# A change to a kernel

A Trainium2 kernel in raw Bass. Each change is traced through the code before it is run; then its result is given, and at the end why.

## The inputs

From the reference program:

~~~python
kernel_name = 'mk_seq_preln_d1_jaxref_r4_172ec9'
_drawn_inputs = setup_inputs
def setup_inputs(seed: int=0):
    np.random.seed(seed)
    _w = jnp.asarray
    def _L0_attn_setup():
        import jax, jax.numpy as jnp
        import numpy as np
        NUM_HEADS = 16
        key = jax.random.key(seed)
        ks = jax.random.split(key, 5)
        B, N, C = (4, 512, 256)
        s = 0.02
        return {'x': jax.random.normal(ks[0], (B, N, C), jnp.float32), 'w_qkv': jax.random.normal(ks[1], (C, 3 * C), jnp.float32) * s, 'b_qkv': jnp.zeros((3 * C,), jnp.float32), 'w_proj': jax.random.normal(ks[2], (C, C), jnp.float32) * s, 'b_proj': jnp.zeros((C,), jnp.float32)}
    _L0_attn_in = _L0_attn_setup()
    def _L0_ffn_setup():
        import jax, jax.numpy as jnp
        import numpy as np
        B, S, H = (4, 512, 256)
        E, K = (8, 2)
        I_R, I_S = (4 * H, 8 * H)
        CAP_FACTOR = 1.25
        SCALE = 1.0
        key = jax.random.key(seed)
        ks = jax.random.split(key, 9)
        std = 0.02
        return {'x': jax.random.normal(ks[0], (B, S, H), jnp.float32), 'router_w': std * jax.random.normal(ks[1], (E, H), jnp.float32), 'rg': std * jax.random.normal(ks[2], (E, H, I_R), jnp.float32), 'ru': std * jax.random.normal(ks[3], (E, H, I_R), jnp.float32), 'rd': std * jax.random.normal(ks[4], (E, I_R, H), jnp.float32), 'sg': std * jax.random.normal(ks[5], (H, I_S), jnp.float32), 'su': std * jax.random.normal(ks[6], (H, I_S), jnp.float32), 'sd': std * jax.random.normal(ks[7], (I_S, H), jnp.float32)}
    _L0_ffn_in = _L0_ffn_setup()
    _d = {'L0_attn_x': _L0_attn_in['x'], 'L0_attn_w_qkv': _L0_attn_in['w_qkv'], 'L0_attn_b_qkv': _L0_attn_in['b_qkv'], 'L0_attn_w_proj': _L0_attn_in['w_proj'], 'L0_attn_b_proj': _L0_attn_in['b_proj'], 'L0_ffn_router_w': _L0_ffn_in['router_w'], 'L0_ffn_rg': _L0_ffn_in['rg'], 'L0_ffn_ru': _L0_ffn_in['ru'], 'L0_ffn_rd': _L0_ffn_in['rd'], 'L0_ffn_sg': _L0_ffn_in['sg'], 'L0_ffn_su': _L0_ffn_in['su'], 'L0_ffn_sd': _L0_ffn_in['sd']}
    _x0 = _d['L0_attn_x']
    _d['L0_attn_x'] = jax.random.normal(jax.random.fold_in(jax.random.key(seed), 1), (8, 512, 256), dtype=_x0.dtype)
    del _x0
    return _d
def setup_inputs(seed=0):
    import zlib
    import numpy as np
    out = dict(_drawn_inputs(seed))
    spreads = {'L0_attn_b_qkv': (0.0, 0.1), 'L0_attn_b_proj': (0.0, 0.1)}
    factors = {'L0_attn_w_qkv': 8.0,
     'L0_ffn_router_w': 3.384,
     'L0_ffn_rg': 3.016,
     'L0_ffn_ru': 2.978,
     'L0_ffn_rd': 2.975}
    for name, (base, spread) in spreads.items():
        noise = np.random.default_rng([zlib.crc32(name.encode()), seed]).standard_normal(out[name].shape)
        drawn = base * np.exp(spread * noise) if base else spread * noise
        out[name] = jnp.asarray(drawn.astype(out[name].dtype))
    for name, factor in factors.items():
        out[name] = (out[name] * factor).astype(out[name].dtype)
    return out
~~~

## The kernel

This version passes the check below. Parts that the changes do not touch are left out, as marked.

~~~python
from contextlib import ExitStack
import concourse.bass as bass
from concourse import mybir
F32 = mybir.dt.float32
F32R = mybir.dt.float32r
BF16 = mybir.dt.bfloat16
U32 = mybir.dt.uint32
ALU = mybir.AluOpType
ACT = mybir.ActivationFunctionType
AX = mybir.AxisListType
P = 128
NB, SEQ, C = 8, 512, 256
NH, HD = 16, 16
CT = C // P
TT = SEQ // P
KT = SEQ // P
GRP = 4
NG = NH // GRP
PAIRS = NH // 2
NE, IR, IS = 8, 4 * C, 8 * C
TOKENS = NB * SEQ
CAP = int(1.25 * TOKENS / NE)
SLOTS = NE * CAP
LN_EPS = 1e-5
RMS_EPS = 1.1920928955078125e-07
SCALE = HD ** -0.5
# ... lines 27 to 33 stand in the diff
PIECE = 3 * CT * IR // PIECES
def piece_parts(n):
    parts, at, end = [], n * PIECE, (n + 1) * PIECE
    while at < end:
        k, off = divmod(at, CT * IR)
        m = min(end - at, CT * IR - off)
        parts.append((k, slice(off, off + m)))
        at += m
    return parts
PARTS_BEFORE = [sum(len(piece_parts(m)) for m in range(n)) for n in range(PIECES + 1)]
PARTS = PARTS_BEFORE[PIECES]
def count(eng, value):
    return max(value, 0) if isinstance(value, int) else eng.to_reg(value)
def counts(eng, *values):
    return [count(eng, v) for v in values]
def flat(tensor):
    return tensor[:].rearrange("p a b -> p (a b)")
def one_batch(view, n):
    return view[n] if isinstance(n, int) else view[bass.ds(n, 1)].rearrange("b p t c -> (b p) t c")
class Reader:
    def __init__(self):
        self.sem, self.value = None, 0
    def is_(self, sem, value):
        self.sem, self.value = sem, value
def attention_block(nc, x, w_qkv, b_qkv, w_proj, b_proj, router_w, sg, su, sd,
                    x1_dram, x2t_dram, slots_dram, rows_dram, recip_dram, keep):
    with ExitStack() as ctx:
# ... lines 61 to 67 left out
        before = sb("before", [P, P], BF16)
# ... lines 69 to 77 left out
        q_st = keep["w_hi"][0][0][:].rearrange("p (h n) -> p h n", n=SEQ), keep["w_hi"][0][1][:].rearrange("p (h n) -> p h n", n=SEQ)
# ... lines 79 to 83 left out
        wp = sb("wp", [P, NG, C])
# ... lines 85 to 93 left out
        v_aug = sb("v_aug", [P, KT, NH, 2 * HD])
        mx = sb("mx", [P, 2, 2 * TT])
        mt_hi = sb("mt_hi", [2 * TT, 2, P], F32R)
        mt_lo = sb("mt_lo", [2 * TT, 2, P], F32R)
        probs = sb("probs", [P, 2, GRP, KT, SEQ])
        o_sb = sb("o_sb", [P, 2, SEQ])
        den = sb("den", [P, HD])
        rden = sb("rden", [P, HD])
        r_wide = sb("r_wide", [P, SEQ])
        heads = sb("heads", [P, NG, SEQ])
# ... lines 104 to 166 left out
        mt_split = sem("mt_split")
        max_loaded = [sem(f"max_loaded{n}") for n in range(2)]
# ... lines 169 to 171 left out
        o_copied = sem("o_copied")
        den_loaded = sem("den_loaded")
        den_inverted = sem("den_inverted")
        recip_stored = sem("recip_stored")
# ... lines 176 to 208 left out
        def _(sp):
            sp.dma_start(xs, xv[0]).then_inc(x_loaded, DMA)
            sp.dma_start(wq_raw, w_qkv.rearrange("(c p) n -> p c n", p=P)).then_inc(wq_loaded, DMA)
            for m in range(4):
                first = (m % 2) * C + (m // 2) * P
                for j in range(2):
                    sp.dma_start(bias_qk[j:P:2, m:m + 1],
                                 b_qkv[first:first + P].rearrange("(r j d a) -> j r d a", j=2, d=HD, a=1)[j]
                                 ).then_inc(bias_loaded, DMA)
            for t in range(2):
                sp.dma_start(bias_v[:, t, :], b_qkv[2 * C:3 * C].partition_broadcast(P)).then_inc(bias_loaded, DMA)
            sp.dma_start(rw_raw[:], router_w).then_inc(rw_loaded, DMA)
            sp.wait_ge(wp_zeroed, 1)
            wpv = w_proj.rearrange("(g j d) n -> j d g n", g=NG, j=GRP)
            for j in range(GRP):
                sp.dma_start(wp[32 * j:32 * j + HD, :, :], wpv[j]).then_inc(wp_loaded, DMA)
            sp.dma_start(wp[HD:HD + 1, 0, :], b_proj.rearrange("(a n) -> a n", a=1)).then_inc(wp_loaded, DMA)
            def load_pair(i, c):
                n, cc = i + c // PAIRS, c % PAIRS
                tile, row, half, ring = cc // 4, 32 * (cc % 4), (c % 4) // 2, 2 * (c % 2)
                tile_split, old_waited, old_used = counts(
                    sp, 4 * n + 2 * (tile + 1), 8 * (PAIRS * i + c) - 15, 8 * (PAIRS * i + c) - 24)
                sp.wait_ge(qk_split, tile_split)
                sp.wait_ge(s_max_ready, old_waited)
                sp.wait_ge(s_exp_ready, old_used)
                for r, q_part, k_part in ((0, qk_hi, qk_hi), (1, qk_hi, qk_lo), (2, qk_lo, qk_hi)):
# ... lines 235 to 250 stand in the diff
            def load_recip(i, g):
                stored, used = counts(sp, DMA * (NG * i + g + 1), NG * i + g)
                sp.wait_ge(recip_stored, stored)
                sp.wait_ge(heads_done, used)
                sp.dma_start(r_wide[:], recip_dram[g % 2].rearrange("j (a n) -> j a n", a=1).to_broadcast([GRP, 32, SEQ])
                             ).then_inc(recip_loaded, DMA)
            def store_x1(n):
                sp.wait_ge(x1_done, count(sp, 2 * n + 2))
                sp.dma_start(one_batch(x1v, n), xr[:]).then_inc(x1_stored, DMA)
            def load_xr(n):
                read, stored = counts(sp, n, DMA * n)
                sp.wait_ge(ln2_done, read)
                sp.wait_ge(x1_stored, stored)
                sp.dma_start(xr[:], one_batch(xv, n)).then_inc(xr_loaded, DMA)
            def store_x2t(n):
                sp.wait_ge(x2t_copied, count(sp, CT * (n + 1)))
                sp.dma_start(x2tv[:, :, bass.ds(n * SEQ, SEQ)], x2t[:]).then_inc(x2t_stored, DMA)
            def load_x(n):
                sp.wait_ge(ln1_done, count(sp, n))
                sp.dma_start(xs, one_batch(xv, n)).then_inc(x_loaded, DMA)
# ... lines 271 to 288 stand in the diff
                        store_x1(i - 1)
                    if s == 12 and not first:
                        store_x2t(i - 1)
                    if s == 14:
                        load_xr(i)
            load_x(1)
# ... lines 295 to 301 stand in the diff
            body(NB - 2, False, False, False)
            body(NB - 1, False, True, False)
            sp.wait_ge(v_copied, NG * NB)
            sp.wait_ge(xt_ready, CT * NB)
            sp.wait_ge(rows_zeroed, DMA * ZERO_STORES)
            for dst, src in zip(keep["raw"][0], (sg.rearrange("(c p) n -> p c n", p=P)[:, :, 0:IR],
                                                 su.rearrange("(c p) n -> p c n", p=P)[:, :, 0:IR],
# ... lines 309 to 315 stand in the diff
            store_x2t(NB - 1)
            sp.wait_ge(x1_stored, DMA * NB)
            sp.wait_ge(x2t_stored, DMA * NB)
        @block.gpsimd
        def _(pool):
            pool.memset(ident[:], 0.0).then_inc(consts_made, 1)
            pool.memset(before[:], 0.0).then_inc(consts_made, 1)
            pool.memset(zeros, 0.0).then_inc(consts_made, 1)
            pool.memset(ones[:], 1.0).then_inc(consts_made, 1)
            pool.memset(minus_half[:], -0.5).then_inc(consts_made, 1)
            pool.iota(expert_no[:], pattern=[[0, TT], [1, NE]], base=0, channel_multiplier=0,
                      allow_small_or_imprecise_dtypes=True).then_inc(consts_made, 1)
            pool.iota(rank[:], pattern=[[0, TT], [-1, NE]], base=NE, channel_multiplier=0,
                      allow_small_or_imprecise_dtypes=True).then_inc(consts_made, 1)
            pool.wait_ge(consts_made, 7)
            pool.affine_select(out=ident[:], in_=ident[:], compare_op=ALU.not_equal, fill=1.0, base=0,
                               pattern=[[-1, P]], channel_multiplier=1).then_inc(consts_made, 1)
            pool.affine_select(out=before[:], in_=before[:], compare_op=ALU.is_ge, fill=1.0, base=0,
                               pattern=[[-1, P]], channel_multiplier=1).then_inc(consts_made, 1)
            zv = slots_dram.rearrange("(n p r) c -> n p (r c)", p=P, r=4)
            for n in range(ZERO_STORES - 1):
                pool.dma_start(zv[n], zeros).then_inc(rows_zeroed, DMA)
# ... lines 338 to 344 left out
            def rms_of(n):
                made, summed = counts(pool, 9, TT * (n + 1))
# ... lines 347 to 351 left out
            def normalise_heads(i, g):
                loaded, projected = counts(pool, DMA * (NG * i + g + 1), 2 * (i + g // NG))
                pool.wait_ge(recip_loaded, loaded)
                pool.wait_ge(proj_ready, projected)
                pool.tensor_tensor(heads[:, g % NG, :], o_sb[:, g % 2, :], r_wide[:], ALU.mult).then_inc(heads_done, 1)
            def dispatch(n):
                if isinstance(n, int) and n == 0:
                    pool.wait_ge(rows_zeroed, DMA * ZERO_STORES)
                made, known = counts(pool, 9, n + 1)
# ... lines 361 to 367 left out
            def body(i, first, last):
                for g in range(NG):
                    if g == 0 and not last:
# ... lines 371 to 392 left out
        def _(act):
            act.wait_ge(wq_loaded, DMA)
            for c in range(CT):
                for part in range(2):
                    src = wq_raw[:, c, part * C:(part + 1) * C].rearrange("p (r j d) -> p r d j", j=2, d=HD)
                    dst = wq_hi[:, c, part * C:(part + 1) * C].rearrange("p (r d j) -> p r d j", j=2, d=HD)
                    act.activation(dst, src, ACT.Copy).then_inc(wq_hi_done, 1)
                act.activation(wq_hi[:, c, 2 * C:], wq_raw[:, c, 2 * C:], ACT.Copy).then_inc(wq_hi_done, 1)
            def xt_hi_part(n, c):
                act.wait_ge(xt_ready, count(act, CT * n + c + 1))
                act.activation(xt_hi[:, c, :], m_ps[:], ACT.Copy).then_inc(xt_hi_done, 1)
            def qk_hi_part(n, m):
                ready, left = counts(act, 4 * n + m + 1, 8 * (PAIRS * (n - 1) + 4 * (m // 2) + 3) + 1)
                act.wait_ge(qk_ready, ready)
                act.wait_ge(s_max_ready, left)
                act.activation(qk_hi[:, m, :], m_ps[:], ACT.Identity, bias=bias_qk[:, m:m + 1]).then_inc(qk_hi_done, 1)
            def mt_hi_part(i, c):
                ready, used = counts(act, PAIRS * i + c + 1, 8 * (PAIRS * i + c) - 15)
                act.wait_ge(mt_ready, ready)
                act.wait_ge(s_exp_ready, used)
                act.activation(mt_hi[:, c % 2, :], m_ps[0:2 * TT, 0:P], ACT.Copy).then_inc(mt_hi_done, 1)
            def exps(i, s, k):
                g = s // GRP
                ready, used = counts(act, KT * (NH * i + s) + k + 1, NG * i + g - 1)
                act.wait_ge(s_exp_ready, ready)
                act.wait_ge(pv_done, used)
                act.activation(probs[:, g % 2, s % GRP, k, :], s_exp[k % 2][:], ACT.Exp,
                               scale=SCALE).then_inc(exp_done, 1)
            def copy_o(i, g):
                ready, used = counts(act, NG * i + g + 1, NG * i + g - 1)
# ... lines 423 to 428 stand in the diff
                act.wait_ge(ms_done, read)
                for t in range(TT):
                    act.activation(sq[:], xn2[:, t, :], ACT.Square, accum_out=ssq[:, t:t + 1]).then_inc(ssq_done, 1)
                    act.wait_ge(ssq_done, count(act, TT * n + t + 1))
            def x2t_part(n, c):
                ready, stored, used = counts(act, CT * n + c + 1, DMA * n, n)
                act.wait_ge(x2t_ready, ready)
                act.wait_ge(x2t_stored, stored)
                act.wait_ge(logits_ready, used)
                act.activation(x2t[:, c, :], m_ps[:], ACT.Copy).then_inc(x2t_copied, 1)
            def copy_logits(n):
                act.wait_ge(logits_ready, count(act, n + 1))
                act.activation(lgt[:], m_ps[:, 0:P], ACT.Copy).then_inc(lgt_copied, 1)
            def gap_exp(n):
                act.wait_ge(gap_known, count(act, n + 1))
                act.activation(gap[:, 1, :], gap[:, 0, :], ACT.Exp).then_inc(gap_exp_done, 1)
# ... lines 445 to 456 stand in the diff
                        if s in XT_SLOTS:
                            xt_hi_part(i + 1, XT_SLOTS.index(s))
                        if s in QK_SLOTS:
                            qk_hi_part(i + 1, QK_SLOTS.index(s))
                    if not first:
                        if s == 10:
                            x2t_part(i - 1, 0)
                        if s == 11:
                            copy_logits(i - 1)
# ... lines 466 to 471 stand in the diff
            xt_hi_part(0, 0)
            xt_hi_part(0, 1)
            act.wait_ge(bias_loaded, DMA * 10)
# ... lines 475 to 486 stand in the diff
                for k, cols in piece_parts(n):
                    act.activation(keep["w_hi"][0][k][:, cols], flat(keep["raw"][0][k])[:, cols],
                                   ACT.Copy).then_inc(keep["w_hi_done"], 1)
            squares(NB - 1)
            x2t_part(NB - 1, 0)
            x2t_part(NB - 1, 1)
            copy_logits(NB - 1)
            gap_exp(NB - 1)
        @block.vector
        def _(dve):
            dve.memset(wp[:], 0.0).then_inc(wp_zeroed, 1)
            dve.memset(rwt[:], 0.0).then_inc(dve_consts, 1)
            for h in range(2):
                dve.memset(q_st[h][0:96, :, :].bitcast(F32), 0.0).then_inc(dve_consts, 1)
                dve.memset(k_st[h][0:96, :, :].bitcast(F32), -1.0).then_inc(dve_consts, 1)
            dve.memset(v_aug[:], 1.0).then_inc(dve_consts, 1)
            dve.memset(base[:], 0.0).then_inc(dve_consts, 1)
            def ln_stats(n, src, st, mv, steps, stats):
                for t in range(TT):
                    dve.bn_stats(st[:, t, :], src[:, t, :]).then_inc(steps, 1)
                made, known = counts(dve, 7, 2 * TT * n + TT)
                dve.wait_ge(dve_consts, made)
# ... lines 509 to 531 left out
            def v_part(n, t):
                ready, copied = counts(dve, 2 * n + t + 1, NG * n)
                dve.wait_ge(v_ready, ready)
                dve.wait_ge(v_copied, copied)
                dve.tensor_tensor(v_new[:, 2 * t:2 * t + 2, :], m_ps[:].rearrange("p (t c) -> p t c", t=2),
                                  bias_v[:], ALU.add).then_inc(v_biased, 1)
            def v_copy(n, g):
                biased, used = counts(dve, 2 * n + 2, NG * n + g - 3)
                dve.wait_ge(v_biased, biased)
                dve.wait_ge(pv_done, used)
                dve.tensor_copy(v_aug[:, :, GRP * g:GRP * g + GRP, 0:HD],
                                v_new[:, :, 64 * g:64 * g + 64].rearrange("p t (h d) -> p t h d", h=GRP)
                                ).then_inc(v_copied, 1)
            def row_max(i, s, q):
                dve.wait_ge(s_max_ready, count(dve, TT * (NH * i + s) + q + 1))
                dve.tensor_reduce(mx[:, (s // 2) % 2, TT * (s % 2) + q:TT * (s % 2) + q + 1], s_max[q][:],
                                  AX.X, ALU.max).then_inc(max_done, 1)
            def mt_lo_part(i, c):
                dve.wait_ge(mt_hi_done, count(dve, PAIRS * i + c + 1))
                dve.tensor_tensor(mt_lo[:, c % 2, :], m_ps[0:2 * TT, 0:P], mt_hi[:, c % 2, :].bitcast(F32),
                                  ALU.subtract).then_inc(mt_split, 1)
            def invert_den(i, g):
                loaded, stored = counts(dve, DMA * (NG * i + g + 1), DMA * (NG * i + g))
                dve.wait_ge(den_loaded, loaded)
                dve.wait_ge(recip_stored, stored)
                dve.reciprocal(rden[:], den[:]).then_inc(den_inverted, 1)
            def add_x(n, t):
                ready, loaded = counts(dve, 2 * n + t + 1, DMA * (n + 1))
                dve.wait_ge(proj_ready, ready)
                dve.wait_ge(xr_loaded, loaded)
                part = xr[:, 2 * t:2 * t + 2, :]
                dve.tensor_tensor(part, m_ps[:].rearrange("p (t c) -> p t c", t=2), part, ALU.add).then_inc(x1_done, 1)
# ... lines 564 to 566 left out
            def ln2_b(n):
                ready, sent = counts(dve, n + 1, DMA * 2 * TT * n)
# ... lines 569 to 580 left out
            def read_logits(n):
                ready, known = counts(dve, n + 1, n + 1)
                dve.wait_ge(lg_ready, ready)
                dve.wait_ge(rms_done, known)
                dve.tensor_tensor(lg[:], m_ps[:, 0:P].rearrange("p (t e) -> p t e", t=TT)[:, :, 0:NE],
                                  over_experts(rrms[:]), ALU.mult).then_inc(logits_read, 1)
# ... lines 587 to 610 left out
            def read_positions(n):
                done = SLOT_STEPS * n
                dve.wait_ge(pos_ready, count(dve, n + 1))
                for t in range(TT):
                    dve.tensor_tensor(pos[:, t, :], m_ps[:, NE * t:NE * t + NE], base[:], ALU.add).then_inc(slot_steps, 1)
                    dve.tensor_tensor(base[:], base[:], m_ps[:, NE * (TT + t):NE * (TT + t) + NE],
                                      ALU.add).then_inc(slot_steps, 1)
                    done = done + 2
                    dve.wait_ge(slot_steps, count(dve, done))
                dve.scalar_tensor_tensor(out=slot_all[:], in0=expert_no[:], scalar=float(CAP), in1=pos[:],
                                         op0=ALU.mult, op1=ALU.add).then_inc(pos_read, 1)
            def number(n):
# ... lines 623 to 639 left out
                sent, last = counts(dve, DMA * 2 * TT * n, done + 7)
                dve.wait_ge(rows_sent, sent)
                dve.wait_ge(slot_steps, last)
                dve.tensor_copy(row_no[:], slot[:]).then_inc(rows_known, 1)
                dve.tensor_copy(keep["row_no"][:, bass.ds(n, 1), :, :].rearrange("p n k t -> p (n k) t"),
                                slot[:]).then_inc(slot_steps, 1)
            def weigh(n):
                done = SLOT_STEPS * n + 2 * TT
                dve.wait_ge(gap_exp_done, count(dve, n + 1))
                dve.tensor_scalar(total[:], gap[:, 1, :], 1.0, None, ALU.add).then_inc(slot_steps, 1)
                dve.wait_ge(slot_steps, count(dve, done + 9))
                dve.reciprocal(share[:, 0, :], total[:]).then_inc(slot_steps, 1)
                dve.wait_ge(slot_steps, count(dve, done + 10))
                dve.tensor_tensor(share[:, 1, :], gap[:, 1, :], share[:, 0, :], ALU.mult).then_inc(slot_steps, 1)
                dve.wait_ge(slot_steps, count(dve, done + 11))
                dve.tensor_tensor(keep["choice_w"][:, bass.ds(n, 1), :, :].rearrange("p n k t -> p (n k) t"),
                                  share[:], place[:], ALU.mult).then_inc(slot_steps, 1)
            SLOT_STEPS = 2 * TT + 12
            def body(i, first, last):
                for s in range(NH):
                    g, j = s // GRP, s % GRP
                    later_max = not (last and s + GRP >= NH)
# ... lines 662 to 672 stand in the diff
                        invert_den(i, g - 2)
                    if not first:
                        if s == 13:
                            choose(i - 1, 1)
                        if s == 15:
                            weigh(i - 1)
                    if later_max:
# ... lines 680 to 685 stand in the diff
                        if s == 5:
                            v_copy(i, 3)
                        if s in PROJ_SLOTS:
                            add_x(i - 1, PROJ_SLOTS.index(s))
                        if s == 8:
                            ln2_a(i - 1)
                        if s == 9:
                            ln2_b(i - 1)
# ... lines 694 to 699 stand in the diff
                            ln1_a(i + 1)
                        if s == 3:
                            ln1_b(i + 1)
                        if s in XT_SLOTS:
                            xt_lo_part(i + 1, XT_SLOTS.index(s))
                        if s in QK_SLOTS:
                            qk_lo_part(i + 1, QK_SLOTS.index(s))
                        if s in V_SLOTS:
                            v_part(i + 1, V_SLOTS.index(s))
            ln1_a(0)
            ln1_b(0)
            for c in range(CT):
                for part in range(2):
                    dve.wait_ge(wq_hi_done, 3 * c + part + 1)
                    src = wq_raw[:, c, part * C:(part + 1) * C].rearrange("p (r j d) -> p r d j", j=2, d=HD)
                    hi = wq_hi[:, c, part * C:(part + 1) * C].rearrange("p (r d j) -> p r d j", j=2, d=HD)
                    lo = wq_lo[:, c, part * C:(part + 1) * C].rearrange("p (r d j) -> p r d j", j=2, d=HD)
                    dve.tensor_tensor(lo, src, hi.bitcast(F32), ALU.subtract).then_inc(wq_lo_done, 1)
                dve.wait_ge(wq_hi_done, 3 * c + 3)
                dve.tensor_tensor(wq_lo[:, c, 2 * C:], wq_raw[:, c, 2 * C:], wq_hi[:, c, 2 * C:].bitcast(F32),
                                  ALU.subtract).then_inc(wq_lo_done, 1)
            dve.wait_ge(rwt_ready, 1)
# ... lines 722 to 727 left out
            v_part(0, 0)
            v_part(0, 1)
            dve.wait_ge(dve_consts, 7)
            for g in range(NG):
                v_copy(0, g)
            for s in range(GRP):
# ... lines 734 to 743 left out
            for n in range(PIECES):
                for m, (k, cols) in enumerate(piece_parts(n)):
# ... lines 746 to 752 left out
            read_logits(NB - 1)
            choose(NB - 1, 0)
            choose(NB - 1, 1)
            read_positions(NB - 1)
# ... lines 757 to 759 left out
        def _(pe):
            bank = Reader()
            def front_xt(n, c):
                ready, emptied = counts(pe, n + 1, bank.value)
# ... lines 764 to 769 left out
            def front_qk(n, m):
                split, emptied = counts(pe, CT * n + CT, bank.value)
# ... lines 772 to 776 left out
                for k, (w, xp) in enumerate(parts):
# ... lines 778 to 780 left out
            def front_v(n, h):
                pe.wait_ge(bank.sem, count(pe, bank.value))
                for t in (2 * h, 2 * h + 1):
                    out = m_ps[:, C * (t % 2):C * (t % 2) + C]
                    parts = [(xp[:, c, P * t:P * t + P], w[:, c, 2 * C:]) for c in range(CT)
                             for xp, w in ((xt_hi, wq_hi), (xt_hi, wq_lo), (xt_lo, wq_hi))]
                    for k, (xp, w) in enumerate(parts):
                        ins = pe.matmul(out, xp, w, start=(k == 0), stop=(k == len(parts) - 1))
                ins.then_inc(v_ready, 1)
                bank.is_(v_biased, 2 * n + h + 1)
            def scores_max(i, s, q):
                reduced, loaded = counts(pe, TT * (NH * i + s) + q - 3,
                                         6 * DMA * ((PAIRS // 2) * i + s // 4 + 1))
# ... lines 794 to 796 left out
                half, ring = (s // 4) % 2, s % 4
                pe.matmul(s_max[q][:], q_st[half][0:ROWS_MAX, ring, P * q:P * q + P],
                          k_st[half][0:ROWS_MAX, ring, :], start=True, stop=True).then_inc(s_max_ready, 1)
            def scores_exp(i, s, k):
                read, loaded = counts(pe, KT * (NH * i + s) + k - 1, 2 * DMA * ((PAIRS // 2) * i + s // 4 + 1))
                if k == 0 and s % 2 == 0:
                    pe.wait_ge(max_loaded[(s // 2) % 2], loaded)
                pe.wait_ge(exp_done, read)
                half, ring = (s // 4) % 2, s % 4
                pe.matmul(s_exp[k % 2][:], k_st[half][0:ROWS_EXP, ring, P * k:P * k + P],
                          q_st[half][0:ROWS_EXP, ring, :], start=True, stop=True).then_inc(s_exp_ready, 1)
            def pv(i, g, k):
                if k == 0:
                    probs_made, v_there, emptied = counts(pe, KT * GRP * (NG * i + g + 1), NG * i + g + 1, NG * i + g)
                    pe.wait_ge(exp_done, probs_made)
                    pe.wait_ge(v_copied, v_there)
                    pe.wait_ge(o_copied, emptied)
                for j in range(GRP):
                    ins = pe.matmul(o_ps[32 * j:32 * j + 32, :], v_aug[:, k, (GRP * g + j) % NH, :],
# ... lines 816 to 818 left out
            def max_t(i, c):
                reduced, emptied = counts(pe, 2 * TT * (PAIRS * i + c + 1), bank.value)
# ... lines 821 to 823 left out
                bank.is_(mt_split, PAIRS * i + c + 1)
            def project(n, h):
                normal, emptied = counts(pe, NG * n + NG, bank.value)
                pe.wait_ge(heads_done, normal)
                pe.wait_ge(bank.sem, emptied)
                for t in (2 * h, 2 * h + 1):
                    for g in range(NG):
                        ins = pe.matmul(m_ps[:, C * (t % 2):C * (t % 2) + C], heads[:, g, P * t:P * t + P],
                                        wp[:, g, :], start=(g == 0), stop=(g == NG - 1))
                ins.then_inc(proj_ready, 1)
                bank.is_(x1_done, 2 * n + h + 1)
            def back_xt(n, c):
                normal, emptied = counts(pe, n + 1, bank.value)
# ... lines 837 to 842 left out
            def logits(n):
                copied, emptied = counts(pe, CT * n + CT, bank.value)
                pe.wait_ge(x2t_copied, copied)
                pe.wait_ge(bank.sem, emptied)
                for c in range(CT):
                    for t in range(TT):
                        ins = pe.matmul(m_ps[32 * t:32 * t + 32, 0:P], rwt[:, c, :], x2t[:, c, P * t:P * t + P],
                                        start=(c == 0), stop=(c == CT - 1))
                ins.then_inc(logits_ready, 1)
            def logits_t(n):
                pe.wait_ge(lgt_copied, count(pe, n + 1))
                pe.transpose(m_ps[:, 0:P], lgt[:], ident[:]).then_inc(lg_ready, 1)
                bank.is_(logits_read, n + 1)
            def positions(n):
                known, emptied = counts(pe, n + 1, bank.value)
                pe.wait_ge(mask_done, known)
                pe.wait_ge(bank.sem, emptied)
                pe.matmul(m_ps[:, 0:TT * NE], before[:], mask[:], start=True, stop=True)
                pe.matmul(m_ps[:, TT * NE:2 * TT * NE], ones[:], mask[:], start=True, stop=True).then_inc(pos_ready, 1)
                bank.is_(pos_read, n + 1)
            def body(i, first, last):
                for s in range(NH):
                    later_max = not (last and s + GRP >= NH)
                    if not first:
                        if s == 11:
# ... lines 868 to 875 stand in the diff
                        if q == 2:
                            if s % 2 == 0 and not (last and s == 14):
                                max_t(i, s // 2 + 1)
                            if later_max:
                                scores_max(i, s + GRP, 2)
                            if not (first and s < GRP):
                                pv(i, s // GRP - 1, s % GRP)
                            if not last:
                                if s in XT_SLOTS:
                                    front_xt(i + 1, XT_SLOTS.index(s))
                                if s in QK_SLOTS:
                                    front_qk(i + 1, QK_SLOTS.index(s))
# ... lines 888 to 899 stand in the diff
            pe.wait_ge(consts_made, 9)
            pe.wait_ge(rw_loaded, DMA)
            for c in range(CT):
                ins = pe.transpose(m_ps[:, NE * c:NE * c + NE], rw_raw[:, P * c:P * c + P], ident[0:NE, 0:NE])
            ins.then_inc(rwt_ready, 1)
            bank.is_(rwt_copied, 1)
            front_xt(0, 0)
            front_xt(0, 1)
            pe.wait_ge(wq_lo_done, 3 * CT)
            for m in range(4):
                front_qk(0, m)
            front_v(0, 0)
            front_v(0, 1)
            pe.wait_ge(dve_consts, 7)
            for s in range(GRP):
                for q in range(TT):
                    scores_max(0, s, q)
                if s == 1:
                    max_t(0, 0)
            pe.wait_ge(wp_loaded, 5 * DMA)
            body(0, True, False)
            with pe.Fori(1, NB - 1) as i:
# ... lines 922 to 925 left out
            for k in range(KT):
                pv(NB - 1, NG - 1, k)
# ... lines 928 to 933 left out
            positions(NB - 1)
# ... lines 935 to 938 left out
class Tile:
    def __init__(self, kind, index, half=0, odd=0):
        self.kind, self.index, self.half = kind, index, half
        if kind == "first":
            self.no, self.job, self.set, self.cols = index, 0, 0, TILE
        elif kind == "expert":
            self.no, self.job, self.set, self.cols = E0 + 2 * index + half, 1 + index, 1 - odd, SPLIT[half]
        else:
            self.no, self.job, self.set, self.cols = Z0 + index, 1 + NE, (1 + NE) % 2, TILE
        self.rows = self.cols // P
def all_tiles(eng, tile):
    def firsts(n, first, last):
        a, b = Tile("first", 2 * n), Tile("first", 2 * n + 1)
        tile(None if first else Tile("first", 2 * n - 1), a, b, 0, (), None)
        tile(a, b, Tile("expert", 0) if last else Tile("first", 2 * n + 2), 1, range(PIECES) if last else (), 1)
    def experts(n, first, last):
        before = Tile("first", NB - 1) if first else Tile("expert", 2 * n - 1, 1, 1)
        for odd in range(2):
            e = 2 * n + odd
            a, b = Tile("expert", e, 0, odd), Tile("expert", e, 1, odd)
            after = Tile("last", 0) if last and odd else Tile("expert", e + 1, 0, 1 - odd)
# ... lines 960 to 962 left out
    def lasts(n, first, last):
        a, b = Tile("last", 2 * n), Tile("last", 2 * n + 1)
        tile(Tile("expert", NE - 1, 1, 1) if first else Tile("last", 2 * n - 1), a, b, 0, (), None)
        tile(a, b, None if last else Tile("last", 2 * n + 2), 1, (), None)
    for part, turns in ((firsts, NB // 2), (experts, NE // 2), (lasts, NB // 2)):
        part(0, True, False)
        with eng.Fori(1, turns - 1) as n:
            part(n, False, False)
        part(turns - 1, False, True)
def ffn_block(nc, sg, su, sd, rg, ru, rd, x1_dram, x2t_dram, slots_dram, rows_dram, keep, out):
    assert sum(SPLIT) == CAP and NB % 2 == 0 and NE % 2 == 0
    with ExitStack() as ctx:
# ... lines 975 to 1023 left out
        def _(sp):
# ... lines 1025 to 1036 left out
            def slot_rows(t, table):
                first = CAP * t.index + SPLIT[0] * t.half
                return table[bass.ds(first, t.cols), :].rearrange("(t p) c -> p t c", p=P)
            def load_tile(t):
# ... lines 1041 to 1043 left out
                else:
                    sp.dma_start(xt[:], x2tv[:, :, bass.ds(t.index * TILE, TILE)]).then_inc(tile_loaded, DMA)
            def store_tile(t, parity):
                sp.wait_ge(y_done, count(sp, t.no + 1))
                if t.kind == "first":
                    sp.dma_start(one_batch(x1v, t.index), ys[parity][:]).then_inc(y_stored, DMA)
                elif t.kind == "expert":
                    sp.dma_start(slot_rows(t, rows_dram), ys[parity][:, 0:t.rows, :]).then_inc(y_stored, DMA)
                else:
                    sp.dma_start(one_batch(outv, t.index), ys[parity][:]).then_inc(y_stored, DMA)
            def tile(before, t, after, parity, pieces, job):
                if t.kind == "expert" and t.half == 0 and not (isinstance(t.index, int) and t.index + 3 > 1 + NE):
                    load_weights(t.index + 3, t.set)
# ... lines 1057 to 1060 left out
                if t.kind != "expert":
# ... lines 1062 to 1064 left out
                    sp.dma_start(x1[:], one_batch(x1v, t.index)).then_inc(x1_loaded, DMA)
            load_tile(Tile("first", 0))
# ... lines 1067 to 1069 left out
            store_tile(Tile("last", NB - 1), 1)
            sp.wait_ge(y_stored, DMA * END)
        @block.gpsimd
        def _(pool):
            with pool.Fori(0, NB) as n:
                stored, used = counts(pool, DMA * Z0, Z0 + n)
# ... lines 1076 to 1081 left out
                stored, copied = counts(pool, DMA * Z0, 2 * n + 2)
                pool.wait_ge(y_stored, stored)
                pool.wait_ge(picks_copied, copied)
# ... lines 1085 to 1092 left out
        def _(act):
# ... lines 1094 to 1102 left out
            def tile(before, t, after, parity, pieces, job):
                per_step = len(pieces) // FT
                for f in range(FT):
                    no = FT * t.no + f
                    ready, split = counts(act, no + 1, no - 3)
# ... lines 1108 to 1116 left out
                    made, used = counts(act, no + 1, no - 3)
# ... lines 1118 to 1122 left out
            tile_hi_part(Tile("first", 0), 0)
            all_tiles(act, tile)
        @block.vector
        def _(dve):
# ... lines 1127 to 1132 left out
            def finish(t, parity):
                y = y_ps[parity][:, 0:C * t.rows].rearrange("p (t c) -> p t c", c=C)
                summed, stored = counts(dve, FT * (t.no + 1), DMA * (t.no - 1))
# ... lines 1136 to 1139 left out
                elif t.kind == "first":
                    dve.wait_ge(x1_loaded, count(dve, DMA * (t.index + 1)))
                    dve.tensor_tensor(ys[parity][:], y, x1[:], ALU.add).then_inc(y_done, 1)
                else:
                    dve.wait_ge(x1_loaded, count(dve, DMA * (NB + t.index + 1)))
                    dve.tensor_tensor(ys[parity][:], y, x1[:], ALU.add).then_inc(y_read, 1)
                    added, there = counts(dve, t.index + 1, DMA * 2 * TT * (t.index + 1))
                    dve.wait_ge(y_read, added)
                    dve.wait_ge(picked_rows, there)
                    for k in range(2):
# ... lines 1150 to 1157 left out
                        if k == 0:
                            dve.wait_ge(sum_steps, count(dve, SUM_STEPS * t.index + TT))
            def tile(before, t, after, parity, pieces, job):
                per_step = len(pieces) // FT
                for f in range(FT):
# ... lines 1163 to 1166 left out
                    for n in pieces[per_step * f:per_step * (f + 1)]:
                        for m, (k, cols) in enumerate(piece_parts(n)):
# ... lines 1169 to 1178 left out
            tile_lo_part(Tile("first", 0), 0)
            all_tiles(dve, tile)
            finish(Tile("last", NB - 1), 1)
        @block.tensor
        def _(pe):
            def transposes(t, parity):
                loaded, left = counts(pe, DMA * (t.no + 1), t.no - 1)
# ... lines 1186 to 1192 left out
            def gate_up(t, parity, f):
                no = FT * t.no + f
                if f == 0:
                    tile_there, w_there = counts(pe, CT * (t.no + 1), PARTS * (t.job + 1))
# ... lines 1197 to 1199 left out
                for k, ps in ((0, gate[f % 2]), (1, up[f % 2])):
# ... lines 1201 to 1204 left out
                    for m, (w, xp) in enumerate(parts):
                        ins = pe.matmul(ps[:, 0:t.cols], w, xp, start=(m == 0), stop=(m == len(parts) - 1))
                ins.then_inc(gate_up_ready, 1)
            def down(t, parity, f):
                no = FT * t.no + f
                split, left = counts(pe, no + 1, t.no - 1)
# ... lines 1211 to 1214 left out
                for r in range(t.rows):
                    rows = slice(P * r, P * r + P)
                    parts = ((h_hi[f % 4][:, rows], hi), (h_hi[f % 4][:, rows], lo), (h_lo[f % 4][:, rows], hi))
                    for m, (h, w) in enumerate(parts):
# ... lines 1219 to 1232 left out
            for f in (FT - 2, FT - 1):
                down(Tile("last", NB - 1), 1, f)
def program(nc, x, w_qkv, b_qkv, w_proj, b_proj, router_w, rg, ru, rd, sg, su, sd, out):
# ... lines 1236 to 1239 left out
    recip_dram = nc.dram_tensor("recips", [2, GRP, SEQ], F32, kind="Internal").ap()
    with ExitStack() as ctx:
# ... lines 1242 to 1251 left out
        for name in ("raw_loaded", "w_hi_done", "w_split"):
            keep[name] = ctx.enter_context(nc.semaphore(name))
# ... lines 1254 to 1272 left out
~~~

## The check

Each version is built for the chip and then run in the instruction-level simulator with its race detector on. The run must end, and the outputs must be finite and agree with the reference within bounds. A version can fail by a data race, a semaphore race, a deadlock, NaN or inf, wrong values, a read of memory that it has not written, or a refusal by the build. The simulator fills memory that was never written with NaN and refuses most reads of bytes that still belong to an earlier tile. The race detector takes semaphore waits and drains, with what follows from them, as order. Queue order serves between TensorE's matmuls and transposes, except in the row-tile case below; on another engine it does not order a compute instruction's write after an earlier compute instruction's read, whatever the distance. It also counts as data races, when nothing orders them, two engines on one PSUM bank and 32-partition quadrant, reads included; two matmuls from different row tiles of one tiling mode into one bank and quadrant; and two Pool instructions in which different Q7 cores both read or both write the same 16 partitions, the cores being counted from each operand's start partition. A wait on an engine's compute instruction covers its earlier compute instructions. Most reads of SBUF or PSUM bytes last written under another tensor's name are refused, padding included.

## Change 1, to the kernel above

~~~diff
--- before.py
+++ after.py
@@ -27,7 +27,7 @@
 ROWS_MAX = 65
 ROWS_EXP = ROWS_MAX + 2
 FT = IR // P
-XT_SLOTS, QK_SLOTS, V_SLOTS, PROJ_SLOTS = (4, 5), (6, 9, 12, 15), (13, 14), (7, 8)
+XT_SLOTS, QK_SLOTS, V_SLOTS, PROJ_SLOTS = (4, 5), (6, 9, 12, 15), (13, NH), (7, 8)
 ZERO_STORES = SLOTS // P // 4 + 1
 DMA = 16
 PIECES = 2 * FT
@@ -235,16 +235,6 @@
                     for to, part, m in ((q_st, q_part, 2 * tile), (k_st, k_part, 2 * tile + 1)):
                         sp.dma_start(to[half][HD * r:HD * r + HD, ring:ring + 2, :].bitcast(F32),
                                      part[row:row + 32, m, :].bitcast(F32)).then_inc(pair_loaded[c % 2], DMA)
-            def load_max(i, c):
-                half, ring = (c % 4) // 2, 2 * (c % 2)
-                sp.wait_ge(mt_split, count(sp, PAIRS * i + c + 1))
-                for r, part in enumerate((mt_hi, mt_lo)):
-                    row = ROWS_MAX + r
-                    sp.dma_start(q_st[half][row:row + 1, ring:ring + 2, :].bitcast(F32),
-                                 part[:, c % 2, :].bitcast(F32)).then_inc(max_loaded[c % 2], DMA)
-            def load_den(i, g):
-                sp.wait_ge(o_copied, count(sp, NG * i + g + 1))
-                sp.dma_start(den[:], o_sb[HD:P:32, g % 2, :]).then_inc(den_loaded, DMA)
             def store_recip(i, g):
                 sp.wait_ge(den_inverted, count(sp, NG * i + g + 1))
                 sp.dma_start(recip_dram[g % 2].rearrange("j (a n) -> (j a) n", n=HD), rden[:]).then_inc(recip_stored, DMA)
@@ -271,18 +261,12 @@
             def body(i, first, last, more_x):
                 for s in range(NH):
                     g, j = s // GRP, s % GRP
-                    if s % 2 == 0:
-                        if not (last and s // 2 + 3 >= PAIRS):
-                            load_pair(i, s // 2 + 3)
-                    if j == 0 and (not first or g >= 2):
-                        load_den(i, g - 2)
-                    if s % 2 == 0 and not (last and s // 2 + 1 >= PAIRS):
-                        load_max(i, s // 2 + 1)
-                    if not first or g >= 2:
-                        if j == 1:
-                            store_recip(i, g - 2)
-                        if j == 2:
-                            load_recip(i, g - 2)
+                    if j == 2 and (not first or g >= 2):
+                        load_recip(i, g - 2)
+                    if s % 2 == 0 and not (last and s // 2 + 3 >= PAIRS):
+                        load_pair(i, s // 2 + 3)
+                    if j == 1 and (not first or g >= 2):
+                        store_recip(i, g - 2)
                     if s == 5 and more_x:
                         load_x(i + 2)
                     if s == 10 and not first:
@@ -295,7 +279,6 @@
             sp.wait_ge(dve_consts, 7)
             for c in range(3):
                 load_pair(0, c)
-            load_max(0, 0)
             body(0, True, False, True)
             with sp.Fori(1, NB - 2) as i:
                 body(i, False, False, True)
@@ -309,7 +292,6 @@
                                                  sd.rearrange("(f p) n -> p f n", p=P)[:, 0:FT, :])):
                 sp.dma_start(dst[:], src).then_inc(keep["raw_loaded"], DMA)
             for g in (2, 3):
-                load_den(NB - 1, g)
                 store_recip(NB - 1, g)
                 load_recip(NB - 1, g)
             store_x1(NB - 1)
@@ -423,6 +405,18 @@
                 act.wait_ge(pv_done, ready)
                 act.wait_ge(heads_done, used)
                 act.activation(o_sb[:, g % 2, :], o_ps[:], ACT.Copy).then_inc(o_copied, 1)
+            def load_max(i, c):
+                half, ring = (c % 4) // 2, 2 * (c % 2)
+                act.wait_ge(mt_split, count(act, PAIRS * i + c + 1))
+                for r, part in enumerate((mt_hi, mt_lo)):
+                    row = ROWS_MAX + r
+                    act.dma_start(q_st[half][row:row + 1, ring:ring + 2, :].bitcast(F32),
+                                 part[:, c % 2, :].bitcast(F32)).then_inc(max_loaded[c % 2], DMA)
+            def load_den(i, g):
+                copied, inverted = counts(act, NG * i + g + 1, NG * i + g)
+                act.wait_ge(o_copied, copied)
+                act.wait_ge(den_inverted, inverted)
+                act.dma_start(den[:], o_sb[HD:P:32, g % 2, :]).then_inc(den_loaded, DMA)
             def squares(n):
                 normal, read = counts(act, n + 1, n)
                 act.wait_ge(ln2_done, normal)
@@ -445,12 +439,14 @@
             def body(i, first, last):
                 for s in range(NH):
                     g = s // GRP
-                    if s % GRP == 0 and (not first or g >= 2):
-                        copy_o(i, g - 2)
                     if s == 11 and not first:
                         x2t_part(i - 1, 1)
                     exps(i, s, 0)
+                    if s % GRP == 0 and (not first or g >= 2):
+                        copy_o(i, g - 2)
                     exps(i, s, 1)
+                    if s % GRP == 0 and (not first or g >= 2):
+                        load_den(i, g - 2)
                     if s % 2 == 0 and not (last and s == 14):
                         mt_hi_part(i, s // 2 + 1)
                     if not last:
@@ -466,6 +462,8 @@
                         if s == 14:
                             gap_exp(i - 1)
                     exps(i, s, 2)
+                    if s % 2 == 0 and not (last and s == 14):
+                        load_max(i, s // 2 + 1)
                     exps(i, s, 3)
                     if s == 10 and not first:
                         squares(i - 1)
@@ -475,12 +473,14 @@
             for m in range(4):
                 qk_hi_part(0, m)
             mt_hi_part(0, 0)
+            load_max(0, 0)
             body(0, True, False)
             with act.Fori(1, NB - 1) as i:
                 body(i, False, False)
             body(NB - 1, False, True)
-            copy_o(NB - 1, 2)
-            copy_o(NB - 1, 3)
+            for g in (2, 3):
+                copy_o(NB - 1, g)
+                load_den(NB - 1, g)
             act.wait_ge(s_exp_ready, KT * NH * NB)
             act.wait_ge(keep["raw_loaded"], 3 * DMA)
             for n in range(PIECES):
@@ -662,11 +662,8 @@
                     if later_max:
                         row_max(i, s + GRP, 0)
                         row_max(i, s + GRP, 1)
-                    if not first:
-                        if s == 12:
-                            read_logits(i - 1)
-                        if s == 14:
-                            read_positions(i - 1)
+                    if s == 12 and not first:
+                        read_logits(i - 1)
                     if s % 2 == 0 and not (last and s == 14):
                         mt_lo_part(i, s // 2 + 1)
                     if j == 1 and (not first or g >= 2):
@@ -680,6 +677,8 @@
                         row_max(i, s + GRP, 2)
                         row_max(i, s + GRP, 3)
                     if not first:
+                        if NH + s in V_SLOTS:
+                            v_part(i, V_SLOTS.index(NH + s))
                         if s == 1:
                             for gg in range(3):
                                 v_copy(i, gg)
@@ -694,6 +693,7 @@
                         if s == 12:
                             choose(i - 1, 0)
                         if s == 14:
+                            read_positions(i - 1)
                             number(i - 1)
                     if not last:
                         if s == 2:
@@ -868,8 +868,6 @@
                             back_xt(i - 1, 1)
                         if s == 12:
                             logits_t(i - 1)
-                        if s == 14:
-                            positions(i - 1)
                     for q in range(TT):
                         if q < 2 and later_max:
                             scores_max(i, s + GRP, q)
@@ -888,12 +886,16 @@
                                 if s in V_SLOTS:
                                     front_v(i + 1, V_SLOTS.index(s))
                             if not first:
+                                if NH + s in V_SLOTS:
+                                    front_v(i, V_SLOTS.index(NH + s))
                                 if s in PROJ_SLOTS:
                                     project(i - 1, PROJ_SLOTS.index(s))
                                 if s == 10:
                                     back_xt(i - 1, 0)
                                 if s == 11:
                                     logits(i - 1)
+                                if s == 14:
+                                    positions(i - 1)
                         if q == 3 and later_max:
                             scores_max(i, s + GRP, 3)
                         scores_exp(i, s, q)
~~~

### Trace

1. The diff, hunk by hunk.
 - `V_SLOTS` becomes `(13, NH)`; the second V half moves to the next body's s=0.
 - SP loses `load_max` and `load_den`; its slot order becomes `load_recip`, `load_pair`, `store_recip`. The prologue `load_max(0, 0)` and the two epilogue `load_den` calls go.
 - ACT gains `load_max` (mt_split, max_loaded, q_st rows 65-66) and `load_den` (o_copied, new wait on den_inverted, den, den_loaded). `copy_o` moves behind `exps(i, s, 0)`.
 - DVE: `read_positions` moves from before `mt_lo_part` to just before `number`; `v_part(i, 1)` is added at s=0.
 - PE: `positions` moves into q==2 of s=14; `front_v(i, 1)` is added at q==2 of s=0.

2. Does every V half still run once? `s in V_SLOTS` now matches only s=13, giving half 0 of batch i+1. `NH + s in V_SLOTS` matches only s=0, index 1, guarded by `not first`. Batch 0 has both halves in the prologue; batches 1 to 7 get half 0 in bodies 0 to 6 and half 1 in bodies 1 to 7. DVE uses the same two tests, so `v_ready` and `v_biased` reach 2n+2 for every n.

3. Order of users of `m_ps` at s=0 of body i. PE at q==2: `max_t(i, 1)`, later `front_v(i, 1)`. The first sets `bank.is_(mt_split, 8i+2)`, and `front_v` waits for that. DVE runs `mt_lo_part(i, 1)` after row maxima 0 and 1, then row maxima 2 and 3, then `v_part(i, 1)`. The next user, `max_t(i, 2)` at s=2, waits v_biased 2i+2. The orders agree. `row_max(i, 4, 3)` on DVE needs the PE matmul after `front_v`, but `front_v` needs only the earlier `mt_lo_part`. No cycle.

4. Is the tracked bank state at a body's boundary changed? The last user of a non-last body was and is `front_qk(i + 1, 3)` at s=15. In the last body, `positions` at s=14 stays last, as `max_t` is skipped there. The loop-entry lines at 922 are left out, but the state they meet has not changed.

5. Are xt_hi and xt_lo of batch i still whole at s=0? They are next overwritten by `xt_hi_part(i + 1, 0)` at s=4, which waits `xt_ready`, incremented by a PE instruction behind `front_v(i, 1)`; that wait covers the earlier matmul. The xt_lo writer's lines are left out. `v_new`: `v_part` waits v_copied 4i; for i=1 that is the four prologue copies. `v_copy(i, 0..2)` at s=1 waits v_biased 2i+2, made one slot earlier.

6. `positions(i-1)` at s=14. PE runs `max_t(i, 8)`, then `positions`, which waits mt_split and mask_done. DVE runs `mt_lo_part`, the row maxima, then `read_positions`: same order. `front_qk(i + 1, 3)` at s=15 waits pos_read. DVE's `row_max` 3 precedes `read_positions` and needs `scores_max` 3, which PE issues after `positions`; `positions` needs DVE only up to `mt_lo_part`. If the left-out lines raised gap_known only in `number`, ACT's `gap_exp` would stall before `exps(2)`, yet PE's `scores_exp(14, 2)` and `(14, 3)` need exp_done only through k=0 and k=1, both earlier on ACT. This also closes without a cycle.

7. `copy_o` behind `exps(i, s, 0)`: can PE starve? At s=4G, PE issues both `scores_exp` 0 and 1 before `pv(i, G-1, 0)`, which waits o_copied 4i+G-1, hence `copy_o(i, G-2)`. ACT needs only `scores_exp` 0, the pv of finished slots and, in `copy_o`, `heads_done` 4i+G-3, Pool's product for the group two before. `load_den` follows `exps(1)`, whose matmul is also before pv. Closed.

8. `load_den` with absolute group A. It waits o_copied A+1 and den_inverted A. Removing it from SP loses the order after `store_recip(A-1)`, which had waited den_inverted A; the new wait restates it, so the reciprocal has read `den` and DVE has consumed the earlier den_loaded. DVE inverts A-1 three slots before, so ACT is not held by a later event. For body 1, g=-2: thresholds 3 and 2, real counts. `o_sb` half A%2 is rewritten by `copy_o(A+2)` after heads_done A+1, which follows recip_loaded, recip_stored, den_inverted and den_loaded of A.

9. DRAM scratch: `store_recip(A+2)` against `load_recip(A)`. The store waits den_inverted A+3, which traces back through `load_den(A+2)` and `copy_o(A+2)` to heads_done A+1 and so recip_loaded A+1. Ordered.

10. `load_max` with absolute pair c. SP's version followed `load_pair(c+2)`, with its s_exp_ready 8c-8. On ACT, `load_max(i, s//2+1)` comes after `exps(i, s, 2)`, which waited s_exp_ready 4(16i+s)+3. With s=2(c-1) within the batch, that is 8c-5. So PE passed its wait for pair c-2 on max_loaded[c%2], and pair c-4's readers of those q_st rows are done. Source: mt_split c+1 follows `mt_hi_done`. Its reuse by `mt_hi_part(c+2)` waits s_exp_ready 8c+1, a matmul issued after max_loaded for c.

11. First `load_max(0, 0)`: `q_st[h][0:96]` was memset by DVE, and SP's wait `dve_consts, 7` no longer precedes it. The mt_split increment comes from a DVE instruction behind those memsets, and a wait covers an engine's earlier ones. The left-out prologue places `mt_lo_part(0, 0)`; its former consumer needed it too.

12. Does `load_max` deadlock? It waits for DVE's `mt_lo_part` of the same slot, which needs `mt_hi_part`, earlier on ACT, and two row maxima. PE needs max_loaded for that pair only at s+2. Closed.

13. SP order: `load_recip` before `load_pair` at j==2. At s=4G+2, `load_recip` waits for the store of s=4G+1, hence DVE at slot 4G+1, which needs heads up to 4G+5, pair 2G+2, loaded at SP slot 4G-2. No cycle. In the epilogue, `copy_o(7, 3)` waits heads_done 30; `load_den(7, 3)` waits den_inverted 31, from the group 2 chain through SP.

14. Legality: the Trainium skill says plain DMAs issued from ACT are HWDGE, as from SP. The access patterns are identical to the old ones, without cast.

15. No fault was found. The riskiest new access is ACT's write of `den` by `load_den`, closed by `act.wait_ge(den_inverted, inverted)`; next is `front_v(i, 1)` in `m_ps`, closed by its wait on `bank.sem`. The version is expected to pass; the remaining doubt lies in the left-out epilogue and choose lines.

Verdict before the run: it passes the check (chance of passing: 86 in 100).

### Result

The version passed the check.

## Why change 1 passed

A near version failed with a data race:

~~~text
RaceCondition: Single-core race (core 0)
WRITE(den) without proper synchronization with prior op READ(den) which is DVE instruction #1179, but this WRITE is only synchronized with DVE instructions through #1156. The current op is SDMA packets on HWDGE queue of Activation (qActDynamicHW) engines 0,1,2,3 (#159 on engine 0).
Prior Instruction I-3251 : DVE Reciprocal wait:S[recip_stored]>=480 out=[dt.float32@rden_set:[[16, 128], [1, 16]]] in=[dt.float32@den_set:[[16, 128], [1, 16]]]  update:S[den_inverted]++1
[cut]
~~~

From that version to this one:

~~~diff
--- before.py
+++ after.py
@@ -414,5 +414,7 @@
                                  part[:, c % 2, :].bitcast(F32)).then_inc(max_loaded[c % 2], DMA)
             def load_den(i, g):
-                act.wait_ge(o_copied, count(act, NG * i + g + 1))
+                copied, inverted = counts(act, NG * i + g + 1, NG * i + g)
+                act.wait_ge(o_copied, copied)
+                act.wait_ge(den_inverted, inverted)
                 act.dma_start(den[:], o_sb[HD:P:32, g % 2, :]).then_inc(den_loaded, DMA)
             def squares(n):
~~~

`den` is one buffer, rewritten by each `load_den`, so each must come after DVE's reciprocal of the group before. On SP, `store_recip(NB - 1, 2)` stood before `load_den(NB - 1, 3)`; its `sp.wait_ge(den_inverted, count(sp, NG * i + g + 1))`, at 31, ordered the two. Moving `load_den` to ACT lost that.

The near version waited only on `o_copied`. In its message the reader is a reciprocal with `S[recip_stored]>=480`. As `DMA * (NG * i + g)`, 480 / 16 = 30 = 4·7 + 2, group 2 of batch 7. The write is on ACT's HWDGE queue, and that reciprocal itself waits `den_loaded` for `load_den(NB - 1, 2)`, so it is `load_den(NB - 1, 3)`, which the final loop issues right behind `load_den(NB - 1, 2)` and `copy_o(NB - 1, 3)`. That copy waits `heads_done` 30, which covers groups 0 to 29 only. The message agrees: DVE was covered through #1156, the reader is #1179.

The added `act.wait_ge(den_inverted, inverted)` takes 4·7 + 3 = 31, so that reciprocal has finished. The rule, from the check: on engines other than TensorE, and for a DMA against a compute instruction, a write after a read needs a path through a semaphore wait or a drain.

On a chip. No chip run of this version is shown, and a pass in the simulator leaves that open.

The trace in hindsight. The forecast was right. Step 8 decided it: it named the lost SP order and the new wait, and its thresholds recount (A + 1 and A; 3 and 2 for body 1). One phrase there is false for the last group: "DVE inverts A-1 three slots before" holds inside a body (slot 4G - 3 against 4G), but for A = 31 ACT issues `load_den` after the body, with no slots between, and only the wait at 31 orders it. Step 13 has that 31 right, but its "from the group 2 chain through SP" is false: the increment is DVE's, after ACT's `load_den(NB - 1, 2)`, and all it needs from SP is the store of group 1 (`recip_stored` 480). The bank order of steps 3 and 4 recounts. Steps 5, 6 and 11 rested partly on left-out lines (who raises `xt_ready` and `gap_known`, where `mt_lo_part(0, 0)` stands); the pass settles those doubts for the simulator.

To carry over. When a DMA that refills a single buffer moves to another engine's queue, list the waits of its old queue neighbours and restate the one that covered the buffer's last reader. Check the epilogue, where two refills are issued back to back, apart from the loop.
